# A change to a kernel

A Trainium2 kernel in Tile for eight cores. Each change is traced through the code before it is run; then its result is given, and at the end why.

## The inputs

From the reference program:

~~~python
kernel_name = 'mk_conv_attn_hybrid_d2_conv_nchw256_r4_57004c'
~~~

The reference program's inputs, by name, type and shape, before any split over the cores:

~~~text
x: bfloat16 [8, 64, 56, 56]
L0_conv_weight: bfloat16 [64, 576]
L1_attn_Wq: bfloat16 [64, 64]
L1_attn_bq: bfloat16 [64]
L1_attn_Wk: bfloat16 [64, 64]
L1_attn_bk: bfloat16 [64]
L1_attn_Wv: bfloat16 [64, 64]
L1_attn_bv: bfloat16 [64]
L1_ffn_gate_w: bfloat16 [64, 16]
L1_ffn_gate_b: bfloat16 [16]
L1_ffn_w1: bfloat16 [16, 64, 128]
L1_ffn_w2: bfloat16 [16, 64, 128]
L1_ffn_w3: bfloat16 [16, 128, 64]
~~~

## The kernel

This version passes the check below.

~~~python
import numpy as np
import concourse.bass as bass
from concourse import mybir
BF = mybir.dt.bfloat16
F32 = mybir.dt.float32
FH = mybir.dt.float16
I32 = mybir.dt.int32
U16 = mybir.dt.uint16
AF = mybir.ActivationFunctionType
ALU = mybir.AluOpType
AX = mybir.AxisListType
HW = 3136
NB = 7
QB = 448
NK = 25
TT_ = 112
E = 16
def input_shard_spec():
    return {"x": (("core_a", "core_b", "hbm"), None, None, None)}
def bc(ap, dim, n):
    u = ap.unsqueeze(dim)
    s = list(u.shape)
    s[dim] = n
    return u.broadcast_to(s)
def kernel(tc, ins, outs):
    nc = tc.nc
    V, S, G, P, Y = nc.vector, nc.scalar, nc.gpsimd, nc.tensor, nc.sync
    x = ins["x"][0].rearrange("c h w -> c (h w)")
    out = outs[0]
    ident_np = np.eye(128, dtype=np.float32)
    cent_np = np.zeros((128, 64), np.float32)
    cent_np[:64] = np.eye(64) - 1.0 / 64
    g4_np = np.zeros((128, 128), np.float32)
    for p in range(128):
        for m in range(128):
            if p // 4 == (m % 64) // 2:
                g4_np[p, m] = 0.25
    cf_np = np.concatenate([ident_np, g4_np], axis=1)
    cb_np = np.concatenate([ident_np, cent_np], axis=1)
    st_np = np.zeros((128, 64), np.float32)
    st_np[:64], st_np[64:] = np.eye(64), np.eye(64)
    cm_np = np.zeros((128, 65), np.float32)
    cm_np[:64, 0:64] = cent_np[:64]
    cm_np[:64, 64] = 1.0 / 64
    cb_np = np.concatenate([cb_np, st_np, cm_np], axis=1)
    cf_d = nc.inline_tensor(cf_np, name="cf_const")
    cb_d = nc.inline_tensor(cb_np, name="cb_const")
    ch_np, CH = consts16()
    ch_d = nc.inline_tensor(ch_np, name="ch_const")
    cr_np = np.zeros((128, 135), np.float32)
    for p in range(112):
        cr_np[p, p % 16:128:16] = 1
        cr_np[p, 128 + p // 16] = 1
    cr_d = nc.inline_tensor(cr_np, name="cr_const")
    from contextlib import ExitStack
    with ExitStack() as st:
        cst = st.enter_context(tc.sbuf_pool(name="cst", bufs=1))
        big = st.enter_context(tc.sbuf_pool(name="big", bufs=1))
        wk = st.enter_context(tc.sbuf_pool(name="wk", bufs=2))
        pS = st.enter_context(tc.psum_pool(name="ps_s", bufs=2))
        pU = st.enter_context(tc.psum_pool(name="ps_u", bufs=1))
        pM = st.enter_context(tc.psum_pool(name="ps_m", bufs=1))
        free, held = ["m0", "m1", "m2"], {}
        def bank(name, hold=False):
            tag = free.pop(0)
            tl = (pU if tag == "U" else pM).tile([128, 512], F32, name=name, tag=tag)
            if hold:
                held[id(tl)] = (tag, tl)
            else:
                free.append(tag)
            return tl
        def drop(tl):
            free.append(held.pop(id(tl))[0])
        def bank2(name):
            return pS.tile([128, 2, 512], F32, name=name, tag="sp")
        pst = ExitStack()
        pro = pst.enter_context(tc.sbuf_pool(name="pro", bufs=1))
        x128 = pro.tile([128, 1568], BF, name="x128")
        Y.dma_start(out=x128[:], in_=x.rearrange("c (t f) -> (c t) f", t=2))
        xr = big.tile([128, HW], BF, name="xr")
        cf = cst.tile([128, 256], F32, name="cf")
        G.dma_start(out=cf[:], in_=cf_d[:, :])
        cb = cst.tile([128, 321], BF, name="cb")
        G.dma_start(out=cb[:], in_=cb_d[:, :])
        cw = cst.tile([64, 576], BF, name="cw")
        S.dma_start(out=cw[:], in_=ins["L0_conv_weight"][:, :])
        identf, g4 = cf[:, 0:128], cf[:, 128:256]
        ident, cent = cb[:, 0:128], cb[0:64, 128:192]
        stk = cb[:, 192:256]
        centm = cb[0:64, 256:321]
        qkv = cst.tile([64, 3, 64], BF, name="qkv")
        for i, n in enumerate(("Wq", "Wk", "Wv")):
            Y.dma_start(out=qkv[:, i, :], in_=ins["L1_attn_" + n][:, :])
        bqv = cst.tile([64, 1], BF, name="bqv")
        Y.dma_start(out=bqv[:], in_=ins["L1_attn_bq"][:].unsqueeze(1))
        S.dma_start(out=xr[0:64, :], in_=x)
        Y.dma_start(out=xr[64:128, :], in_=x)
        warm = cst.tile([128, 512], BF, name="warm")
        V.memset(warm[:], 0.0)
        onesf = cst.tile([128, 1], F32, name="onesf")
        G.memset(onesf[:], 1.0)
        eps5 = cst.tile([128, 1], F32, name="eps5")
        G.memset(eps5[:], 1e-5)
        sq0 = cst.tile([128, 1], F32, name="sq0")
        S.activation(sq0[:], eps5[:], AF.Sqrt)
        xp = pro.tile([128, 58, 58], FH, name="xp")
        G.memset(xp[0:64, 0, :], 0.0)
        G.memset(xp[0:64, 57, :], 0.0)
        G.memset(xp[64:128, 56:58, :], 0.0)
        G.memset(xp[:, :, 0:1], 0.0)
        G.memset(xp[:, :, 57:58], 0.0)
        tT = big.tile([64, HW], FH, name="tT")
        xaug = big.tile([128, NK, 64], FH, name="xaug")
        G.memset(xaug[:, :, 63:64], 1.0)
        kT = big.tile([128, HW], FH, name="kT")
        qT = big.tile([128, HW], FH, name="qT")
        lq = cst.tile([64, 2, 64], FH, name="lq")
        waug = cst.tile([128, 66], F32, name="waug")
        wmn = cst.tile([128, 1], F32, name="wmn")
        G.memset(waug[:], 0.0)
        ch = cst.tile([128, ch_np.shape[1]], FH, name="ch")
        cr = cst.tile([128, 135], F32, name="cr")
        gw = cst.tile([128, E], BF, name="gw")
        gb = cst.tile([128, E], BF, name="gb")
        wpad = cst.tile([128, 2, E, 256], BF, name="wpad")
        w3d = cst.tile([128, E, 2, 64], BF, name="w3d")
        K = {n: ch[0:p_, o_:o_ + w_] for n, (p_, o_, w_) in CH.items()}
        PEe = mybir.EngineType.PE
        ms = ExitStack()
        ms.enter_context(tc.manual_schedule(engines={PEe, mybir.EngineType.Activation}))
        def heat(n, rhs):
            for _ in range(n):
                P.matmul(wb[:], warm[:, 0:128], rhs, start=True, stop=True)
        bst = cst.tile([128, 4, 6], F32, name="bst")
        for i in range(4):
            V.bn_stats(bst[:, i, :], x128[:, i * 392:(i + 1) * 392])
        mv = cst.tile([128, 2], F32, name="mv")
        V.bn_aggr(mv[:], bst[:].rearrange("p a b -> p (a b)"))
        V.scalar_tensor_tensor(mv[:, 1:2], mv[:, 0:1], mv[:, 0:1], mv[:, 1:2], op0=ALU.mult, op1=ALU.add)
        wb = bank("warm")
        heat(8, warm[:])
        cps = bank("cps")[:].bitcast(BF).rearrange("p (k o) -> p k o", o=64)
        cwv = cw[:].rearrange("o (c t) -> o c t", t=9)
        for kw in range(3):
            P.transpose(cps[0:64, kw, :], cwv[:, :, kw], ident[0:64, 0:64])
            P.transpose(cps[0:64, 3 + kw, :], cwv[:, :, 6 + kw], ident[0:64, 0:64])
            P.transpose(cps[64:128, kw, :], cwv[:, :, 3 + kw], ident[0:64, 0:64])
        gps = bank("gps")
        P.matmul(gps[:, 0:2], g4, mv[:], start=True, stop=True)
        cwt = cst.tile([128, 6, 64], BF, name="cwt")
        S.copy(cwt[0:64, :, :], cps[0:64, 0:6, :])
        S.copy(cwt[64:128, 0:3, :], cps[64:128, 0:3, :])
        gs = cst.tile([128, 2], F32, name="gs")
        V.tensor_copy(gs[:], gps[:, 0:2])
        gv = cst.tile([128, 4], F32, name="gv")
        V.scalar_tensor_tensor(gv[:, 0:1], gs[:, 0:1], gs[:, 0:1], gs[:, 1:2], op0=ALU.mult, op1=ALU.subtract)
        S.activation(gv[:, 1:2], gv[:, 0:1], AF.Sqrt, bias=eps5[:], scale=-1.0)
        V.reciprocal(gv[:, 2:3], gv[:, 1:2])
        V.scalar_tensor_tensor(gv[:, 3:4], gs[:, 0:1], -1.0, gv[:, 2:3], op0=ALU.mult, op1=ALU.mult)
        heat(7, xr[:, 0:512])
        xr3 = xr[:].rearrange("p (h w) -> p h w", h=56)
        cuts = [0, 17, 33, 49, 56]
        for s_ in range(4):
            lo, hi = cuts[s_], cuts[s_ + 1]
            V.tensor_scalar(xp[0:64, 1 + lo:1 + hi, 1:57], xr3[0:64, lo:hi], gv[0:64, 2:3], gv[0:64, 3:4], op0=ALU.mult, op1=ALU.add)
            if s_ < 2:
                S.activation(xp[64:128, lo:hi, 1:57], xr3[64:128, lo:hi], AF.Identity, scale=gv[64:128, 2:3], bias=gv[64:128, 3:4])
            else:
                V.tensor_scalar(xp[64:128, lo:hi, 1:57], xr3[64:128, lo:hi], gv[64:128, 2:3], gv[64:128, 3:4], op0=ALU.mult, op1=ALU.add)
        wqa = cst.tile([64, 64], F32, name="wqa")
        wka = cst.tile([64, 64], F32, name="wka")
        wva = cst.tile([64, 64], F32, name="wva")
        for dst, i in ((wqa, 0), (wka, 1), (wva, 2)):
            G.tensor_tensor(dst[:], qkv[:, i, :], qkv[:, i, 63:64].broadcast_to([64, 64]), op=ALU.subtract)
        G.tensor_copy(wqa[:, 63:64], bqv[:])
        wp = pU.tile([128, 512], F32, name="wp", tag="U")
        gm = [cst.tile([64, 64], F32, name=f"gm{i}") for i in range(4)]
        bnd = cst.tile([64, 2], F32, name="bnd")
        g4s = cst.tile([64, 64], F32, name="g4s")
        cv = cst.tile([64, 1], F32, name="cv")
        fl = cst.tile([1, 4], F32, name="fl")
        fli = cst.tile([1, 1], I32, name="fli")
        def bound():
            P.matmul(wp[0:64, 0:64], wqa[:], wka[:], start=True, stop=True)
            P.matmul(wp[0:64, 64:128], qkv[:, 0, :], qkv[:, 1, :], start=True, stop=True)
            P.matmul(wp[0:64, 320:321], qkv[:, 1, :], bqv[:], start=True, stop=True)
            V.tensor_scalar(lq[:], bc(wp[0:64, 0:64], 1, 2), 0.125, None, op0=ALU.mult)
            V.tensor_scalar(gm[0][:], wp[0:64, 64:128], 0.125, None, op0=ALU.mult)
            yield
            for i in range(3):
                P.matmul(wp[0:64, 128 + 64 * i:192 + 64 * i], gm[i][:], gm[i][:], start=True, stop=True)
                V.tensor_copy(gm[i + 1][:], wp[0:64, 128 + 64 * i:192 + 64 * i])
                yield
            V.tensor_tensor(g4s[:], gm[3][:], gm[3][:], op=ALU.mult)
            V.tensor_reduce(bnd[:, 0:1], g4s[:], axis=AX.X, op=ALU.add)
            V.tensor_scalar(cv[:], wp[0:64, 320:321], 0.125, None, op0=ALU.mult)
            V.tensor_tensor(bnd[:, 1:2], cv[:], cv[:], op=ALU.mult)
            yield
            P.matmul(wp[0:1, 322:324], onesf[0:64, :], bnd[:], start=True, stop=True)
            V.tensor_scalar(fl[:, 0:1], wp[0:1, 322:323], 0.0281, None, op0=ALU.is_le)
            V.tensor_scalar(fl[:, 1:2], wp[0:1, 323:324], 5.2, None, op0=ALU.is_le)
            V.tensor_tensor(fl[:, 2:3], fl[:, 0:1], fl[:, 1:2], op=ALU.mult)
            V.tensor_copy(fli[:], fl[:, 2:3])
            yield
            for g in range(2):
                P.matmul(wp[g * 64:(g + 1) * 64, 324:388], wva[:], identf[0:64, 0:64], start=True, stop=True)
            V.tensor_copy(waug[0:63, 0:64], wp[0:63, 324:388])
            V.tensor_copy(waug[64:127, 0:64], wp[64:127, 324:388])
            for g in (63, 127):
                G.dma_start(out=waug[g:g + 1, 0:64], in_=ins["L1_attn_bv"][:].unsqueeze(0))
                Y.dma_start(out=waug[g:g + 1, 64:65], in_=cf[0:1, 0:1])
        bnd_ = bound()
        ngs = [2, 2, 2, 1]
        kks = [[(7 * s_ + i, 128 if 7 * s_ + i < 24 else 64) for i in range(7 if s_ < 3 else 4)] for s_ in range(4)]
        cpt, xct, kpt, vst = {}, {}, {}, {}
        def conv(s_):
            cp = cpt[s_] = bank("cp") if s_ < 3 else bank2("cp")[:, 0, :]
            for k in range(6):
                for g in range(ngs[s_]):
                    b = 2 * s_ + g
                    o = cp[g * 64:(g + 1) * 64, 0:QB]
                    if k < 3:
                        P.matmul(o, cwt[:, k, :], xp[:, 8 * b:8 * b + 8, k:k + 56], start=(k == 0), stop=False)
                    else:
                        P.matmul(o, cwt[0:64, k, :], xp[0:64, 8 * b + 2:8 * b + 10, k - 3:k - 3 + 56], start=False, stop=(k == 5))
            for g in range(ngs[s_]):
                b = 2 * s_ + g
                if g == 0:
                    V.tensor_copy(tT[:, b * QB:(b + 1) * QB], cp[0:64, 0:QB])
                else:
                    S.copy(tT[:, b * QB:(b + 1) * QB], cp[64:128, 0:QB])
        def center(s_):
            xct[s_] = bank("xc")[:, 0:QB].rearrange("p (i c) -> p i c", c=64)
            for i, (k, m) in enumerate(kks[s_]):
                P.matmul(xct[s_][0:m, i, :], xr[0:64, k * 128:k * 128 + m], cent, start=True, stop=False)
                P.matmul(xct[s_][0:m, i, :], tT[:, k * 128:k * 128 + m], cent, start=False, stop=True)
        def spans(s_):
            return [(0, 7, 128)] if s_ < 3 else [(0, 3, 128), (3, 4, 64)]
        def norm_a(s_):
            vst[s_] = wk.tile([128, 3, 7], F32, name="vs")
            sq = wk.tile([128, 7, 64], F32, name="sq")
            for i0, i1, m in spans(s_):
                S.activation(sq[0:m, i0:i1, :], xct[s_][0:m, i0:i1, :], AF.Square)
                V.tensor_reduce(vst[s_][0:m, 0, i0:i1], sq[0:m, i0:i1, :], axis=AX.X, op=ALU.add)
        def norm_b(s_):
            vs = vst[s_]
            for i0, i1, m in spans(s_):
                S.activation(vs[0:m, 1, i0:i1], vs[0:m, 0, i0:i1], AF.Sqrt, bias=eps5[0:m, :], scale=1.0 / 64)
                V.reciprocal(vs[0:m, 2, i0:i1], vs[0:m, 1, i0:i1])
                V.tensor_tensor(xaug[0:m, 7 * s_ + i0:7 * s_ + i1, 0:63], xct[s_][0:m, i0:i1, 0:63],
                                bc(vs[0:m, 2, i0:i1], 2, 63), op=ALU.mult)
        def keys(s_):
            kp = bank2("kp")
            for i, (k, m) in enumerate(kks[s_]):
                for g in range(2):
                    P.matmul(kp[g * 64:(g + 1) * 64, i // 4, (i % 4) * 128:(i % 4) * 128 + m], xaug[0:m, k, :], ident[0:m, 0:m], start=True, stop=True)
            c0 = 896 * s_
            c1 = 512 if s_ < 3 else QB
            V.tensor_copy(kT[:, c0:c0 + c1], kp[:, 0, 0:c1])
            if s_ < 3:
                S.copy(kT[:, c0 + 512:c0 + 896], kp[:, 1, 0:384])
        def query(s_):
            qp = bank2("qp")
            for g in range(ngs[s_]):
                b = 2 * s_ + g
                P.matmul(qp[:, g, 0:QB], lq[:].rearrange('c t d -> c (t d)'), kT[0:64, b * QB:(b + 1) * QB], start=True, stop=True)
                if g == 0 or s_ < 2:
                    S.copy(qT[:, b * QB:(b + 1) * QB], qp[:, g, 0:QB])
                else:
                    V.tensor_copy(qT[:, b * QB:(b + 1) * QB], qp[:, g, 0:QB])
        def loads():
            G.memset(wpad[64:128, 0, :, :], 0.0)
            wz = G.memset(wpad[0:64, 1, :, :], 0.0)
            with tc.issue_after(getattr(wz, "ins", wz)):
                G.dma_start(out=ch[:], in_=ch_d[:, :])
                G.dma_start(out=cr[:], in_=cr_d[:, :])
            V.tensor_copy(wpad[0:64, 0, 0, 0:256:128], gv[0:64, 2:4])
            V.tensor_copy(wpad[64:128, 1, 0, 0:256:128], gv[64:128, 2:4])
            V.tensor_copy(w3d[:, 0, :, 0], gv[:, 2:4])
            Y.dma_start(out=gw[0:64, :], in_=ins["L1_ffn_gate_w"][:, :])
            Y.dma_start(out=gw[64:128, :], in_=ins["L1_ffn_gate_w"][:, :])
            Y.dma_start(out=gb[:], in_=ins["L1_ffn_gate_b"][:].partition_broadcast(128))
            for g in range(2):
                for j, n in enumerate(("w1", "w2")):
                    Y.dma_start(out=wpad[g * 64:(g + 1) * 64, g, :, j * 128:(j + 1) * 128],
                                in_=ins["L1_ffn_" + n][:, :, :].rearrange("e c h -> c e h"))
            for g in range(2):
                Y.dma_start(out=w3d[:, :, g, :], in_=ins["L1_ffn_w3"][:, :, :].rearrange("e h o -> h e o"))
        nx = lambda: next(bnd_, None)
        conv(0); nx()
        conv(1); nx()
        center(0); norm_a(0)
        conv(2); norm_b(0); loads(); nx()
        center(1); norm_a(1)
        conv(3); nx()
        norm_b(1)
        keys(0)
        center(2); norm_a(2); nx()
        query(0)
        norm_b(2)
        keys(1)
        center(3); norm_a(3); nx()
        query(1)
        norm_b(3)
        S.activation(sq0[0:64, :], vst[3][0:64, 1, 3:4], AF.Exp)
        keys(2); nx()
        query(2)
        keys(3)
        query(3)
        safe = nc.values_load(fli[0:1, 0:1], min_val=0, max_val=1)
        ms.close()
        def row_max(k0, m):
            qs = lambda p1: qT[0:p1, bass.ds(k0, m)]
            mx = wk.tile([128, NB], F32, name="mx")
            for b in range(NB):
                rp = bank("rp")[:, 0:QB]
                P.matmul(rp[0:m], qs(64), kT[0:64, b * QB:(b + 1) * QB], start=True, stop=True)
                V.tensor_reduce(mx[0:m, b:b + 1], rp[0:m], axis=AX.X, op=ALU.max)
            nm = wk.tile([128, 128], FH, name="nm")
            V.memset(nm[:], 0.0)
            for c in (63, 127):
                V.tensor_reduce(nm[0:m, c:c + 1], mx[0:m, :], axis=AX.X, op=ALU.max, negate=True)
            rq = bank("rq")
            P.matmul(rq[:, 0:m], nm[0:m, :], ident[0:m, 0:m], start=True, stop=True)
            V.tensor_tensor(qs(128), qs(128), rq[:, 0:m], op=ALU.add)
        with tc.If(safe == 0):
            with tc.For_i(0, 24, 1) as k_:
                row_max(k_ * 128, 128)
            row_max(24 * 128, 64)
        V.tensor_reduce(wmn[:], waug[:, 0:64], axis=AX.X, op=ALU.add)
        V.tensor_scalar(waug[:, 65:66], wmn[:], 1.0 / 64, None, op0=ALU.mult)
        V.tensor_scalar(waug[:, 0:64], waug[:, 0:64], waug[:, 65:66], None, op0=ALU.subtract)
        pst.close()
        oall = big.tile([64, HW], BF, name="oall")
        every = big.tile([64, 8, HW], BF, name="every")
        ov = out[:, :, :, :].rearrange("b c h w -> c b (h w)")
        clock = [0]
        def publish(q0, n, last):
            e_ = every[:, :, q0:q0 + n]
            while clock[0]:
                yield 0.3
            clock[0] = 1
            with tc.collective(replica_groups=[list(range(8))], shared_outs=[e_], sems=1) as cc:
                (recv,) = cc.sems
                cc.remote_dma_broadcast_einops(e_, oall[:, q0:q0 + n], remote_sem=recv, repeat="R p f -> S p R f")
                if not last:
                    yield 4.0
                cc.wait_inc(recv, 16, acquire=[e_])
            clock[0] = 0
            Y.dma_start(out=ov[:, :, q0:q0 + n], in_=e_)
        with tc.sbuf_pool(name="ex", bufs=6) as exp_pool, tc.sbuf_pool(name="sbp", bufs=2) as sbp:
            queue, att, live = [], [True], []
            now = [0.0]
            def mm(o, lhsT, rhs, dyn=False, **kw):
                n = 1
                for d_ in o.shape[1:]:
                    n *= d_
                now[0] += 0.11 if dyn else 0.02 + n * (0.00045 if att[0] else 0.0006)
                P.matmul(o, lhsT, rhs, **kw)
            dve = [0.0]
            class Paced:
                def __getattr__(self, name):
                    f = getattr(nc.vector, name)
                    def call(*a, **kw):
                        n = 0
                        for ap in a[:2]:
                            if hasattr(ap, "shape"):
                                m_ = 1
                                for d_ in ap.shape[1:]:
                                    m_ *= d_
                                n = max(n, m_)
                        dve[0] = max(dve[0], now[0]) + 0.08 + n * 0.00105
                        return f(*a, **kw)
                    return call
            V = Paced()
            def step(ent):
                try:
                    ent[1] = now[0] + (next(ent[0]) or 0.0)
                except StopIteration:
                    queue.remove(ent)
            def tick():
                for ent in list(queue):
                    if ent[1] <= now[0] + 0.05 and dve[0] <= now[0] + 0.8:
                        step(ent)
            def drain():
                while queue:
                    ready = [e_ for e_ in queue if e_[1] <= now[0] + 0.01]
                    if not ready:
                        now[0] = min(e_[1] for e_ in queue)
                        continue
                    for ent in ready:
                        for _ in range(ent[2]):
                            if ent in queue and ent[1] <= now[0] + 0.01:
                                step(ent)
            units = [(b, k) for b in range(NB) for k in range(13)]
            U_, ub_ = {}, {}
            pend, live_u = [], [None]
            def scores(b, kp_):
                n = 2 if kp_ < 12 else 1
                m = 128 if kp_ < 12 else 64
                sp = bank2("sp")
                for a in range(n):
                    k = 2 * kp_ + a
                    P.matmul(sp[0:m, a, 0:QB], kT[a * 64:(a + 1) * 64, k * 128:k * 128 + m],
                             qT[a * 64:(a + 1) * 64, b * QB:(b + 1) * QB], start=True, stop=True)
                return sp
            def expo(kp_, sp):
                n = 2 if kp_ < 12 else 1
                m = 128 if kp_ < 12 else 64
                pe = exp_pool.tile([128, 2, QB], BF, name="pe")
                S.activation(pe[0:m, 0:n, :], sp[0:m, 0:n, 0:QB], AF.Exp)
                return pe
            def av(b, kp_, pe):
                if kp_ == 0:
                    U_[b] = pU.tile([128, 512], F32, name="U", tag="U")
                n = 2 if kp_ < 12 else 1
                m = 128 if kp_ < 12 else 64
                for a in range(n):
                    k = 2 * kp_ + a
                    P.matmul(U_[b][a * 64:(a + 1) * 64, 0:QB], xaug[0:m, k, :], pe[0:m, a, :],
                             start=(k < 2), stop=(k >= 23))
                live_u[0] = b if kp_ < 12 else None
                if kp_ == 12:
                    ub_[b] = wk.tile([128, QB], F32, name="ub")
                    V.tensor_copy(ub_[b][:], U_[b][:, 0:QB])
                    done(b)
            def post(b, sb, off):
                ub = ub_[b]
                yield 1.2
                ob = bank("O")
                O = ob[0:TT_, 0:264].rearrange("p (i d) -> p i d", i=4)
                for i in range(4):
                    mm(O[:, i, :], ub[:, i * TT_:(i + 1) * TT_], waug[:], start=True, stop=True)
                tkb = bank("tk")
                tk = tkb[0:TT_, 0:260].rearrange("p (i d) -> p i d", i=4)
                for i in range(4):
                    k = 4 * b + i
                    mm(tk[:, i, :], xr[0:64, k * TT_:(k + 1) * TT_], centm, start=True, stop=False)
                    mm(tk[:, i, :], tT[:, k * TT_:(k + 1) * TT_], centm, start=False, stop=True)
                rd = wk.tile([TT_, 4], F32, name="rd")
                V.reciprocal(rd[:], O[:, :, 64])
                t2 = wk.tile([TT_, 4, 64], F32, name="t2", bufs=3)
                V.tensor_tensor(t2[:], O[:, :, 0:64], bc(rd[:], 2, 64), op=ALU.mult)
                m2 = wk.tile([TT_, 4], F32, name="m2")
                V.tensor_tensor(m2[:], O[:, :, 65], rd[:], op=ALU.mult)
                V.tensor_tensor(t2[:], t2[:], tk[:, :, 0:64], op=ALU.add)
                V.tensor_tensor(m2[:], m2[:], tk[:, :, 64], op=ALU.add)
                xn = wk.tile([TT_, 4, 2, 64], BF, name="xn")
                V.tensor_copy(xn[:, :, 0, :], t2[:])
                V.tensor_tensor(xn[:, :, 1, :], t2[:], xn[:, :, 0, :], op=ALU.subtract)
                yield 1.4
                sq = wk.tile([TT_, 4, 64], F32, name="sq2")
                S.activation(sq[:], t2[:], AF.Square, scale=0.125)
                yield 0.8
                while len(free) < 2:
                    yield 0.3
                xlp = bank("xlp", True)
                for i in range(4):
                    mm(xlp[:, i * TT_:(i + 1) * TT_], xn[:, i, :, :].rearrange("p a c -> p (a c)"), ident[0:TT_, 0:TT_], start=True, stop=True)
                G.tensor_tensor(sb["t2b"][:, off:off + 4, :], t2[:], bc(m2[:], 2, 64), op=ALU.add)
                v2 = wk.tile([TT_, 4], F32, name="v2")
                V.tensor_reduce(v2[:], sq[:], axis=AX.X, op=ALU.add)
                rs = rsqrt(V, G, wk, v2[:], 1e-5, TT_, 4)
                xh = wk.tile([TT_, 4, 64], FH, name="xh")
                G.tensor_tensor(xh[:], t2[:], bc(rs[:], 2, 64), op=ALU.mult)
                yield 0.5
                xTl = wk.tile([128, QB], BF, name="xTl")
                S.copy(xTl[:], xlp[:, 0:QB])
                drop(xlp)
                yield 1.2
                lb = bank("lp")
                lp = lb[0:TT_, 0:64].rearrange("p (i e) -> p i e", i=4)
                for i in range(4):
                    mm(lp[:, i, :], xTl[:, i * TT_:(i + 1) * TT_], gw[:], start=True, stop=True)
                lg = wk.tile([TT_, 4, E], F32, name="lg")
                V.tensor_tensor(lg[:], lp, bc(rs[:], 2, E), op=ALU.mult)
                V.tensor_tensor(lg[:], lg[:], bc(gb[0:TT_, :], 1, 4), op=ALU.add)
                for i in range(4):
                    V.max(sb["m8"][:, off + i, :], lg[:, i, :])
                yield 0.5
                for i in range(4):
                    V.max_index(sb["mi"][:, off + i, :], sb["m8"][:, off + i, :], lg[:, i, :])
                sb["posts"] += 1
                yield 2.0
                xtp = bank("xtp")
                for i in range(4):
                    for g in range(2):
                        mm(xtp[g * 64:(g + 1) * 64, i * TT_:(i + 1) * TT_], xh[:, i, :], ident[0:TT_, 0:TT_], start=True, stop=True)
                V.tensor_copy(sb["xT"][:, off * TT_:(off + 4) * TT_], xtp[:, 0:QB])
            def experts(sb, nt, q0):
                while sb["posts"] < sb["nb"] or sum(live) > 1:
                    yield 0.3
                live.append(1)
                yield 0.6
                nch = sb["nch"]
                hc = nch // 2
                fcol = sb["fcol"]
                rcol = sb["rcol"]
                t = lambda nm, sh, dt_=F32: sbp.tile(sh, dt_, name=nm)
                ef = t("ef", [TT_, 2, nt])
                V.tensor_copy(ef[:], sb["mi"][:, :, 0:2].rearrange("p i r -> p r i"))
                dl = t("dl", [TT_, 2, nt])
                V.tensor_tensor(dl[:, 0, :], sb["m8"][:, :, 1], sb["m8"][:, :, 0], op=ALU.subtract)
                oh = t("oh", [TT_, 2, nt, E], FH)
                io16 = K["io64"][0:TT_, 0:E].unsqueeze(1).unsqueeze(1).broadcast_to([TT_, 2, nt, E])
                V.tensor_tensor(oh[:], io16, bc(ef[:], 3, E), op=ALU.is_equal)
                m12 = t("m12", [TT_, nt, E], FH)
                V.tensor_tensor(m12[:], oh[:, 0], oh[:, 1], op=ALU.add)
                yield 1.3
                S.activation(dl[:, 1, :], dl[:, 0, :], AF.Tanh, scale=0.5)
                d16 = t("d16", [TT_, 2, nt], FH)
                V.tensor_scalar(d16[:, 0, :], dl[:, 1, :], -0.25, 0.25, op0=ALU.mult, op1=ALU.add)
                V.tensor_scalar(d16[:, 1, :], dl[:, 1, :], 0.25, 0.25, op0=ALU.mult, op1=ALU.add)
                cb_ = bank("cnt")
                for i in range(nt):
                    mm(cb_[0:E, 0:1], m12[:, i, :], K["ones"][0:TT_, 0:1], start=(i == 0), stop=(i == nt - 1))
                yield 0.5
                ct = t("ct", [E, 1])
                V.tensor_copy(ct[:], cb_[0:E, 0:1])
                cc_ = t("cc_", [E, 14])
                V.tensor_scalar(cc_[:], K["th"][0:E, 0:14], ct[:, 0:1], None, op0=ALU.is_lt)
                ce = t("ce", [E, 2])
                V.tensor_reduce(ce[:, 0:1], cc_[:], axis=AX.X, op=ALU.add)
                ceb = t("ceb", [E, 128], FH)
                V.tensor_scalar(ceb[:], K["ones"][0:E, :], ce[:, 0:1], None, op0=ALU.mult)
                yield 1.2
                while len(free) < 2:
                    yield 0.3
                rb = bank("rank", True)
                rp = rb[0:TT_, 0:nt * E]
                m12f = m12[:].rearrange("p i e -> p (i e)")
                mm(rp, K["tri"], m12f, start=True, stop=False, skip_group_check=True)
                for d_ in range(1, nt):
                    mm(rb[0:TT_, d_ * E:nt * E], K["ones"][0:TT_, 0:TT_], m12f[:, 0:(nt - d_) * E], start=False, stop=False, skip_group_check=True)
                mm(rp, ceb[:, 0:TT_], K["su64"][:, 0:nt * E], start=False, stop=True, skip_group_check=True)
                ib = bank("incl")
                mm(ib[0:E, 0:1], K["ui"], ceb[:, 0:1], start=True, stop=True)
                V.tensor_copy(ce[:, 1:2], ib[0:E, 0:1])
                gm_ = t("gm_", [E, 48], FH)
                V.tensor_scalar(gm_[:, 0:nch], K["io64"][0:E, 0:nch], ce[:, 1:2], None, op0=ALU.is_ge)
                yield 0.6
                tm = t("tm", [TT_, 2, nt, E])
                V.tensor_tensor(tm[:], oh[:], bc(rp.rearrange("p (i e) -> p i e", i=nt), 1, 2), op=ALU.mult)
                drop(rb)
                pos = t("pos", [TT_, 2, nt])
                V.tensor_reduce(pos[:], tm[:], axis=AX.X, op=ALU.add)
                yield 0.8
                ib = bank("cnum")
                mm(ib[0:1, 64:64 + nch], K["ones"][0:E, 0:1], gm_[:, 0:nch], start=True, stop=True, skip_group_check=True)
                eid = t("eid", [1, 48], I32)
                V.tensor_scalar(eid[:, 0:nch], ib[0:1, 64:64 + nch], 15.0, 0.0, op0=ALU.min, op1=ALU.max)
                pi = t("pi", [TT_, 3, 2 * nt], I32)
                V.tensor_copy(pi[:, 0, :], pos[:].rearrange("p r i -> p (r i)"))
                V.tensor_scalar(pi[:, 1, :], pi[:, 0, :], 63, None, op0=ALU.bitwise_and)
                V.tensor_scalar(pi[:, 2, :], pi[:, 0, :], 6, None, op0=ALU.arith_shift_right)
                pf = t("pf", [TT_, 2, 2 * nt])
                V.tensor_copy(pf[:], pi[:, 1:3, :])
                ne = 2 * nt
                yield 0.7
                A = t("A", [TT_, ne, 64], FH)
                for r in range(2):
                    if r:
                        yield 0.6
                    V.tensor_tensor(A[:, r * nt:(r + 1) * nt, :], bc(K["io64"][0:TT_, :], 1, nt), bc(pf[:, 0, r * nt:(r + 1) * nt], 2, 64), op=ALU.is_equal)
                yield 0.6
                B = t("B", [TT_, ne, 48], FH)
                V.tensor_tensor(B[:, :, 0:nch], bc(K["io64"][0:TT_, 0:nch], 1, ne), bc(pf[:, 1, :], 2, nch), op=ALU.is_equal)
                tk = K["tok"][0:TT_, 0:nt].unsqueeze(1).unsqueeze(3).broadcast_to([TT_, 2, nt, nch])
                (G if att[0] else V).tensor_tensor(B[:, :, 0:nch].rearrange("p (r i) n -> p r i n", r=2), B[:, :, 0:nch].rearrange("p (r i) n -> p r i n", r=2), tk, op=ALU.mult)
                R = t("R", [TT_, 2, nt, 7])
                V.tensor_tensor(R[:], bc(pos[:], 3, 7), cr[0:TT_, 128:135].unsqueeze(1).unsqueeze(1).broadcast_to([TT_, 2, nt, 7]), op=ALU.mult)
                yield 3.0 if nt > 4 else 2.0
                tb = bank("tokp")
                for j in range(ne):
                    mm(tb[0:64, 0:nch], A[:, j, :], B[:, j, 0:nch], start=(j == 0), stop=(j == ne - 1))
                tks = t("tks", [64, 48], FH)
                V.memset(tks[:, nch:48], 0.0)
                V.tensor_copy(tks[:, 0:nch], tb[0:64, 0:nch])
                yield 0.9
                fb = bank("fidx")
                fv = fb[:, 0:192].rearrange("p (n a) -> p a n", a=4)
                for a in range(4):
                    mm(fv[:, a, :], K["rep"][:, a * 128:(a + 1) * 128], tks[:], start=True, stop=True)
                fi = t("fi", [128, fcol], U16)
                V.tensor_copy(fi[0:64, :], fb[0:64, 0:fcol])
                V.tensor_copy(fi[64:128, :], fb[64:128, hc * 4:hc * 4 + fcol])
                rbk = bank("ridx")
                mm(rbk[:, 0:ne * 7], cr[0:TT_, 0:128], R[:].rearrange("p r i c -> p (r i c)"), start=True, stop=True)
                ri = t("ri", [128, rcol], U16)
                V.memset(ri[:, nt * 7:rcol], 0)
                V.tensor_copy(ri[0:64, 0:nt * 7], rbk[0:64, 0:nt * 7])
                V.tensor_copy(ri[64:128, 0:nt * 7], rbk[64:128, nt * 7:ne * 7])
                xg = t("xg", [128, fcol * 16], BF)
                for c in range(0, fcol, 60):
                    w = min(60, fcol - c)
                    G.indirect_copy(xg[:, c * 16:(c + w) * 16], sb["xT"][:, :], fi[:, c:c + w], i_know_this_is_slow=True)
                db = bank("dTp")
                mm(db[0:ne, 0:TT_], d16[:].rearrange("p r i -> p (r i)"), ident[0:TT_, 0:TT_], start=True, stop=True)
                dT = t("dT", [ne, TT_], FH)
                V.tensor_copy(dT[:], db[0:ne, 0:TT_])
                yield 4.0 if nt > 4 else 3.0
                ys = t("ys", [128, nch * 64], BF)
                def up(c0, n):
                    if att[0]:
                        while len(free) < 2:
                            yield 0.3
                        hb = bank("h", True)
                        hv = hb[:].rearrange("p (a n) -> p a n", a=2)
                    else:
                        hb = hv = bank2("h")
                    for c in range(c0, c0 + n):
                        if (c - c0) % 4 == 0:
                            m = min(4, c0 + n - c)
                            _, ev = nc.values_load_multi_w_load_instructions(
                                eid[0:1, c:c + m], engines=[PEe], min_val=0, max_val=15,
                                skip_runtime_bounds_check_because="clamped to [0, 15] by the vector engine when it is written")
                            evs.extend(ev)
                        j = c - c0
                        x0 = (c % hc) * 64
                        for a in range(2):
                            mm(hv[:, a, j * 64:(j + 1) * 64],
                                     wpad[:, c // hc, bass.ds(evs[c], 1), a * 128:(a + 1) * 128].rearrange("p e h -> p (e h)"),
                                     xg[:, x0:x0 + 64], dyn=True, start=True, stop=True)
                        if j % 2 == 1:
                            yield 0
                    hd.append((hv, c0, n, id(hb) in held, hb))
                def mid():
                    hv, c0, n, tanh, hb = hd.pop(0)
                    w = n * 64
                    h_ = wk.tile([128, 512], BF, name="h_", bufs=5)
                    th = wk.tile([128, 512], BF, name="th")
                    if tanh:
                        S.activation(th[:, 0:w], hv[:, 0, 0:w], AF.Tanh, scale=0.5)
                        u = wk.tile([128, 256], BF, name="u")
                        V.scalar_tensor_tensor(u[:, 0:w], th[:, 0:w], 1.0, hv[:, 0, 0:w], op0=ALU.add, op1=ALU.mult)
                        V.tensor_tensor(h_[:, 0:w], u[:, 0:w], hv[:, 1, 0:w], op=ALU.mult)
                        drop(hb)
                    else:
                        S.activation(th[:, 0:w], hv[:, 0, 0:w], AF.Silu)
                        V.scalar_tensor_tensor(h_[:, 0:w], th[:, 0:w], 2.0, hv[:, 1, 0:w], op0=ALU.mult, op1=ALU.mult)
                    md.append((h_, c0, n))
                def down():
                    yb = bank("yb")
                    first, tot = md[0][1], 0
                    while md and tot + md[0][2] <= 8:
                        h_, c0, n = md.pop(0)
                        for j in range(n):
                            mm(yb[:, tot * 64:(tot + 1) * 64], w3d[:, bass.ds(evs[c0 + j], 1), :, :].rearrange("p e a o -> p (e a o)"),
                                     h_[:, j * 64:(j + 1) * 64], dyn=True, start=True, stop=True)
                            tot += 1
                    if att[0]:
                        V.tensor_copy(ys[:, first * 64:(first + tot) * 64], yb[:, 0:tot * 64])
                    else:
                        S.copy(ys[:, first * 64:(first + tot) * 64], yb[:, 0:tot * 64])
                hd, md, evs = [], [], []
                c0 = 0
                while c0 < nch or hd or md:
                    if md and (sum(m_[2] for m_ in md) > 8 or len(md) > 2 or c0 >= nch and not hd):
                        down()
                    if hd:
                        mid()
                    if c0 < nch:
                        n = min(4 if att[0] else 8, nch - c0)
                        yield from up(c0, n)
                        c0 += n
                    else:
                        yield 1.7
                yr = t("yr", [128, rcol * 16], BF)
                G.indirect_copy(yr[:], ys[:], ri[:], i_know_this_is_slow=True)
                yield 4.5 if nt > 4 else 2.4
                for h in range(nt // 4):
                    dbb = bank("dB")
                    for i in range(4):
                        k = 4 * h + i
                        mm(dbb[:, i * TT_:(i + 1) * TT_], K["sel%d" % nt][:, k * 128:(k + 1) * 128], dT[:], start=True, stop=True)
                    yd = wk.tile([128, QB], BF, name="yd")
                    V.tensor_tensor(yd[:], yr[:, h * QB:(h + 1) * QB], dbb[:, 0:QB], op=ALU.mult)
                    yield 1.0
                    fo = bank("fo")
                    mm(fo[0:64, 0:QB], stk, yd[:], start=True, stop=False, skip_group_check=True)
                    for i in range(4):
                        mm(fo[0:64, i * TT_:(i + 1) * TT_], sb["t2b"][:, 4 * h + i, :], ident[0:TT_, 0:TT_], start=False, stop=(i == 3), skip_group_check=True)
                    V.tensor_copy(oall[:, q0 + h * QB:q0 + (h + 1) * QB], fo[0:64, 0:QB])
                    yield 0
                live.pop()
                last = sb["last"] == NB - 1
                if not last:
                    yield 2.0
                yield from publish(q0, nt * TT_, last)
            def dense(sb, q0):
                while sb["posts"] < 1:
                    yield 0.3
                yield 0.6
                t = lambda nm, sh, dt_=F32: sbp.tile(sh, dt_, name=nm + "_d", bufs=1)
                ef = t("ef", [TT_, 2, 4])
                V.tensor_copy(ef[:], sb["mi"][:, :, 0:2].rearrange("p i r -> p r i"))
                dl = t("dl", [TT_, 2, 4])
                V.tensor_tensor(dl[:, 0, :], sb["m8"][:, :, 1], sb["m8"][:, :, 0], op=ALU.subtract)
                oh = t("oh", [TT_, 2, 4, E], FH)
                io16 = K["io64"][0:TT_, 0:E].unsqueeze(1).unsqueeze(1).broadcast_to([TT_, 2, 4, E])
                V.tensor_tensor(oh[:], io16, bc(ef[:], 3, E), op=ALU.is_equal)
                yield 1.0
                S.activation(dl[:, 1, :], dl[:, 0, :], AF.Tanh, scale=0.5)
                dd = t("dd", [TT_, 2, 4], FH)
                V.tensor_scalar(dd[:, 0, :], dl[:, 1, :], -0.5, 0.5, op0=ALU.mult, op1=ALU.add)
                V.tensor_scalar(dd[:, 1, :], dl[:, 1, :], 0.5, 0.5, op0=ALU.mult, op1=ALU.add)
                V.tensor_tensor(oh[:], oh[:], bc(dd[:], 3, E), op=ALU.mult)
                D = t("D", [TT_, 4, E], FH)
                V.tensor_tensor(D[:], oh[:, 0], oh[:, 1], op=ALU.add)
                yield 1.4
                db = bank("dps")
                for i in range(4):
                    mm(db[0:E, i * TT_:(i + 1) * TT_], D[:, i, :], ident[0:TT_, 0:TT_], start=True, stop=True)
                dT = t("dT", [128, QB], FH)
                G.memset(dT[:], 0.0)
                V.tensor_copy(dT[0:E, :], db[0:E, 0:QB])
                yield 0.8
                while att[0] or dlock[0] or len(free) < 3:
                    yield 0.3
                dlock[0] = 1
                acc = bank("acc", True)
                xT = sb["xT"]
                xd_, sl_, hh_ = {}, {}, {}
                for j in range(11):
                    if j < 8:
                        dbb = bank("dBd")
                        mm(dbb[:, 0:QB], sele[:, j * 128:(j + 1) * 128], dT[:], start=True, stop=True)
                        xd_[j] = exp_pool.tile([128, 2, QB], BF, name="xd", tag="pe")
                        V.tensor_tensor(xd_[j][:, 0, :], xT[:, :], dbb[:, 0:QB], op=ALU.mult)
                        h1 = bank2("h1")
                        for g in range(2):
                            mm(h1[:, g, 0:QB], wpad[g * 64:(g + 1) * 64, g, 2 * j + g, 0:128], xT[g * 64:(g + 1) * 64, :], start=True, stop=True)
                        sl_[j] = exp_pool.tile([128, 2, QB], BF, name="sl", tag="pe")
                        S.activation(sl_[j][:], h1[:, :, 0:QB], AF.Silu)
                    if 1 <= j < 9:
                        i = j - 1
                        hh_[i] = exp_pool.tile([128, 2, QB], BF, name="hh", tag="pe")
                        for g in range(2):
                            h2 = bank("h2")
                            mm(h2[:, 0:QB], wpad[g * 64:(g + 1) * 64, g, 2 * i + g, 128:256], xd_[i][g * 64:(g + 1) * 64, 0, :], start=True, stop=True)
                            V.tensor_tensor(hh_[i][:, g, :], sl_[i][:, g, :], h2[:, 0:QB], op=ALU.mult)
                    if 2 <= j < 10:
                        i = j - 2
                        for g in range(2):
                            mm(acc[g * 64:(g + 1) * 64, 0:QB], w3d[:, 2 * i + g, 0, :], hh_[i][:, g, :], start=(i == 0), stop=(i == 7))
                    for _ in range(6 if j >= 2 else 0):
                        mm(acc[:, QB:512], warm[:, 0:128], warm[:, 0:64], start=False, stop=False, skip_group_check=True)
                    yield 0.4
                yd = wk.tile([128, QB], BF, name="yd")
                S.copy(yd[:], acc[:, 0:QB])
                drop(acc)
                dlock[0] = 0
                yield 0.8
                fo = bank("fo")
                mm(fo[0:64, 0:QB], stk, yd[:], start=True, stop=False, skip_group_check=True)
                for i in range(4):
                    mm(fo[0:64, i * TT_:(i + 1) * TT_], sb["t2b"][:, i, :], ident[0:TT_, 0:TT_], start=False, stop=(i == 3), skip_group_check=True)
                V.tensor_copy(oall[:, q0:q0 + QB], fo[0:64, 0:QB])
                last = sb["last"] == NB - 1
                if not last:
                    yield 2.0
                yield from publish(q0, QB, last)
            dlock = [0]
            sele = ch[:, CH["sele"][1]:CH["sele"][1] + 1024]
            sbs, plan = {}, [(0, 1), (1, 2), (3, 2), (5, 1), (6, 1)]
            for b0, nb in plan:
                nt = 4 * nb
                N = nt * TT_
                nch = (2 * N + 16 * 63) // 64
                nch += nch % 2
                sb = dict(nch=nch, fcol=-(-nch * 2 // 3) * 3, rcol=-(-nt * 7 // 3) * 3, nt=nt, b0=b0, nb=nb, posts=0, last=b0 + nb - 1,
                          t2b=sbp.tile([TT_, nt, 64], BF, name="t2b", bufs=4), xT=sbp.tile([128, N], BF, name="xT", bufs=4),
                          m8=sbp.tile([TT_, nt, 8], F32, name="m8", bufs=4), mi=sbp.tile([TT_, nt, 8], mybir.dt.uint32, name="mi", bufs=4))
                for b in range(b0, b0 + nb):
                    sbs[b] = sb
            def pend_av():
                n = 0
                while pend and n < 4 and (n == 0 or pend[0][0] == b0_):
                    b0_ = pend[0][0]
                    av(*pend.pop(0))
                    n += 1
            def done(b):
                sb = sbs[b]
                queue.append([post(b, sb, 4 * (b - sb["b0"])), now[0], 1])
                if b == sb["last"]:
                    g_ = dense(sb, sb["b0"] * QB) if b >= 5 else experts(sb, sb["nt"], sb["b0"] * QB)
                    queue.append([g_, now[0], 1 if b >= 5 else 3])
            with tc.manual_schedule(engines={PEe, mybir.EngineType.Activation}):
                for i in range(0, len(units), 2):
                    t0 = now[0]
                    cur = [(b, k, scores(b, k)) for b, k in units[i:i + 2]]
                    cur = [(b, k, expo(k, sp)) for b, k, sp in cur]
                    now[0] += 0.6
                    tick()
                    pend_av()
                    if live_u[0] is not None:
                        for _ in range(5):
                            P.matmul(U_[live_u[0]][:, QB:512], warm[:, 0:128], warm[:, 0:64], start=False, stop=False, skip_group_check=True)
                    now[0] = max(now[0] + 0.6, t0 + 0.9)
                    pend.extend(cur)
                    tick()
                    now[0] = max(now[0], t0 + 1.75)
                while pend:
                    pend_av()
                att[0] = False
                free.insert(0, "U")
                drain()
def consts16():
    parts, table, col = [], {}, 0
    def add(name, arr):
        nonlocal col
        full = np.zeros((128, arr.shape[1]), np.float32)
        full[:arr.shape[0]] = arr
        parts.append(full)
        table[name] = (arr.shape[0], col, arr.shape[1])
        col += arr.shape[1]
    k, m = np.arange(112)[:, None], np.arange(112)[None]
    add("tri", (k < m).astype(np.float32))
    add("ones", np.ones((128, 128), np.float32))
    k, m = np.arange(16)[:, None], np.arange(16)[None]
    add("ui", (k <= m).astype(np.float32))
    add("su64", np.tile(64.0 * (k < m), (1, 8)))
    rep = np.zeros((64, 4, 128), np.float32)
    for a in range(4):
        for q in range(128):
            rep[16 * a + q % 16, a, q] = 1
    add("rep", rep.reshape(64, 512))
    add("io64", np.tile(np.arange(64, dtype=np.float32), (128, 1)))
    add("tok", np.arange(112)[:, None] + 112.0 * np.arange(8)[None])
    add("th", np.tile(64.0 * np.arange(14), (128, 1)))
    for nt in (4, 8):
        sel = np.zeros((2 * nt, nt, 128), np.float32)
        for r in range(2):
            for i in range(nt):
                sel[r * nt + i, i, r * 64:(r + 1) * 64] = 1
        add("sel%d" % nt, sel.reshape(2 * nt, nt * 128))
    sele = np.zeros((16, 8, 128), np.float32)
    for j in range(8):
        sele[2 * j, j, 0:64] = 1
        sele[2 * j + 1, j, 64:128] = 1
    add("sele", sele.reshape(16, 1024))
    return np.concatenate(parts, axis=1), table
def rsqrt(V, G, pool, var, eps, p, n):
    v = pool.tile([p, n], F32, name="rs_v")
    V.tensor_scalar(v[:], var, eps, None, op0=ALU.add)
    hi = pool.tile([p, n], I32, name="rs_i")
    V.tensor_scalar(hi[:], v[:].bitcast(I32), 1, None, op0=ALU.arith_shift_right)
    y = pool.tile([p, n], F32, name="rs_y")
    V.tensor_scalar(y[:].bitcast(I32), hi[:], -1.0, float(0x5F3759DF), op0=ALU.mult, op1=ALU.add)
    w = pool.tile([p, n], F32, name="rs_w")
    V.tensor_scalar(w[:], v[:], -0.5, None, op0=ALU.mult)
    a = pool.tile([p, n], F32, name="rs_a")
    for _ in range(2):
        V.tensor_tensor(a[:], y[:], y[:], op=ALU.mult)
        V.tensor_tensor(a[:], a[:], w[:], op=ALU.mult)
        V.scalar_tensor_tensor(y[:], a[:], 1.5, y[:], op0=ALU.add, op1=ALU.mult)
    return y
~~~

## The check

Each version is built for the chip and then run in the instruction-level simulator with its race detector on. The run must end, and the outputs must be finite and agree with the reference within bounds. A version can fail by a data race, a semaphore race, a deadlock, NaN or inf, wrong values, a read of memory that it has not written, or a refusal by the build. The simulator fills memory that was never written with NaN and refuses most reads of bytes that still belong to an earlier tile. Tile gives a tile its slot at its first write; tiles of one tag take their slots in the order in which the code first writes them, while other ready work may be reordered; a deadlock over slots is found when the kernel is built.

## Change 1, to the kernel above

~~~diff
--- before.py
+++ after.py
@@ -711,7 +711,7 @@
                 db = bank("dps")
                 for i in range(4):
                     mm(db[0:E, i * TT_:(i + 1) * TT_], D[:, i, :], ident[0:TT_, 0:TT_], start=True, stop=True)
-                dT = t("dT", [128, QB], FH)
+                dT = sbp.tile([128, QB], FH, name="dT_d", bufs=2)
                 G.memset(dT[:], 0.0)
                 V.tensor_copy(dT[0:E, :], db[0:E, 0:QB])
                 yield 0.8
@@ -762,7 +762,7 @@
                 yield from publish(q0, QB, last)
             dlock = [0]
             sele = ch[:, CH["sele"][1]:CH["sele"][1] + 1024]
-            sbs, plan = {}, [(0, 1), (1, 2), (3, 2), (5, 1), (6, 1)]
+            sbs, plan = {}, [(0, 1), (1, 1), (2, 2), (4, 1), (5, 1), (6, 1)]
             for b0, nb in plan:
                 nt = 4 * nb
                 N = nt * TT_
~~~

### Trace

1. Hunk 1: `dT` in `dense` becomes a direct `sbp.tile` with name `dT_d` and bufs 2 instead of 1, at 448 x 2 = 896 B per partition. Hunk 2: the plan gains a group: (0,1),(1,1),(2,2),(4,1),(5,1),(6,1). It touches `t2b`, `xT`, `m8`, `mi` (bufs=4), every tag used by `experts`, the PSUM tag `sp`, and the number of `publish` calls.

2. Space, in bytes with 32 B padding. cst is about 36288 and big 84736. wk is 28928 and ex 6 x 1792 = 10752. sbp is 2 x 18016 + 4 x 3328 + 1376 = 50720. The sum is 211424, and 896 more gives 212320. The Trainium skill (SBUF) gives about 208 KiB usable. The pool `pro` is closed before `ex` opens. It fits narrowly. The maximum nt is still 8, so no other tag grows.

3. Hunk 1 otherwise: `G.memset(dT[:], 0.0)` covers all 128 partitions, then `V.tensor_copy(dT[0:E, :], ...)` writes rows 0-15 before `sele` multiplies. Two slots only loosen dense(5) against dense(6).

4. Do six groups fit four `t2b`/`xT` slots? Group b=5 takes a slot once group 0 is finished, b=6 once group 1 is. Units per b are 13, two per trip; `done` falls near trips 7, 13, 20, 26, 33, 39 and after the loop. Each generator takes at most one step per `tick()`, two ticks per trip. A post needs about 5 trips and an nt=4 expert about 22 trips. Group 0 ends near trip 34, group 1 near 40. Post(5) writes after 39 and post(6) after 46, so the old reads are emitted earlier.

5. Expert scratch, bufs=2: `sum(live) > 1` admits two generators, and `live.pop()` follows the last read of `yr`, `dT`. Four generators pass through two slots in order. `h_` has 5: groups 0 and 1 run 12 ticks apart, so one has 3 waiting in `md` while the other has at most 2. That holds by a small margin.

6. Publishing: `while clock[0]` serialises six collectives, and the `every` slices are disjoint. Indices hold: nt=4 gives nch 30, fcol 60, rcol 30, the sizes that group 0 already used.

7. PSUM tag `sp` after attention. With `att[0]` false, `up` takes `hb = hv = bank2("h")`, one of two slots, and its reader is `mid()`, emitted only after the `up` has finished. Each `up` yields every second chunk, so its tile is unread at each of those yields. `dense` takes `h1 = bank2("h1")` as well. With one expert in `up`, that makes two tiles. How many experts are in `up` while dense runs?

8. Old plan: group (1,2) has its posts near trip 25 and `up` near 36-47, so it is nearly through when attention ends; only (3,2) has its `up` in `drain`. One expert tile plus one `h1` fit two slots.

9. New plan: (2,2) has its posts near trip 31 but waits for group 0 until about 34. About 11 trips of routing steps (yields 3.0 and 4.0 among them) put its `up` near 42-45. Of its 44 chunks, at least 28 remain for `drain`. Group (4,1) has posts near 38, starts near 40 when group 1 pops, and reaches `up` roughly 7 µs into `drain`.

10. Dense(5): `done` near 39, post near 44, routing until about 47; then `while att[0] or dlock[0] or len(free) < 3` opens early in `drain`. Its trips j=0..7 each take a `bank2("h1")`, around 2 µs per trip. A drain pass gives each expert three steps, 6 chunks. Group (2,2) needs five to eight passes, and (4,1) enters `up` around the third. So both hold an unread `h` tile while dense asks for a third.

11. What then? The first `h1` matmul waits for an `h` slot. Its release needs `mid()`, whose `S.activation(th...)` or `Silu` is emitted later. Under `tc.manual_schedule(engines={PEe, ...Activation})` both queues keep emission order: the remaining `up` matmuls stand behind `h1` on TensorE, and `mid`'s activation stands behind dense's `Silu` on ScalarE. The slot is never released. No held-bank test guards `bank2`.

12. Weighing: the space sum closes with about 500 B, and the four-slot tags close by emission order. The `sp` cycle rests on hand-estimated pacing, but the overlap spans several passes. Forecast: the build finds a slot deadlock among two experts' `h` tiles and dense's `h1`.

Verdict before the run: it deadlocks (chance of passing: 30 in 100).

### Result

The version passed the check.

## Why change 1 passed

A near version deadlocked:

~~~text
concourse.bass_interp.DeadlockException: Deadlock detected!
Tile dT_d_3330 (needed by I-3331, InstMemset from kernel.py::715) is waiting for a slot of tag 'dT_d' (without tag= or offset=, a tile's tag is its name) of pool 'sbp' (bufs=1); all of that tag's slots are held by dT_d_2968.
Tile h2_3374 (needed by I-3375, InstMatmult from kernel.py::359) is waiting for a slot of tag 'm1' of pool 'ps_m' (bufs=1); all of that tag's slots are held by dps_3325.
If the tiles on a line above must be live at the same time, raise bufs= for their tag or give some of them another tag.
[cut]
~~~

From that version to this one:

~~~diff
--- before.py
+++ after.py
@@ -712,5 +712,5 @@
                 for i in range(4):
                     mm(db[0:E, i * TT_:(i + 1) * TT_], D[:, i, :], ident[0:TT_, 0:TT_], start=True, stop=True)
-                dT = t("dT", [128, QB], FH)
+                dT = sbp.tile([128, QB], FH, name="dT_d", bufs=2)
                 G.memset(dT[:], 0.0)
                 V.tensor_copy(dT[0:E, :], db[0:E, 0:QB])
~~~

The easiest place to break is the overlap of `dense` for b=5 and b=6. Each group makes one `dT`, fills it by a memset and a copy, and the eight `dBd` matmuls of trips j=0 to 7 read it. The near version still made it with `t(...)`, which passes `bufs=1`.

Its message shows dT_d_3330 (I-3331, the memset) waiting on dT_d_2968, and h2_3374 waiting for `m1`, held by dps_3325. The code joins the two. `dps` is freed by `V.tensor_copy(dT[0:E, :], db[0:E, 0:QB])`, which follows the memset. The older `dT` is freed only by its last `dBd` matmul. TensorE is under `tc.manual_schedule`, so later `dBd` matmuls stand behind h2_3374. These are groups 5 and 6, though the cut message names no group: only `dense` makes a `dT_d`, and `done` calls it for `b >= 5` alone.

`dT = sbp.tile([128, QB], FH, name="dT_d", bufs=2)` gives the second group its own slot. The memset and copy run, `dps` releases `m1`, and `h2` proceeds. Only two groups use `dense`, so two slots suffice.

The starting kernel has `bufs=1` too. What protected it was likely the emission order under its five-group plan, with the older tile's reads emitted before the `m1` collision; no printed trace shows it.

The deciding rule, that a slot returns only after its tile's last access, comes from the code and message.

On a chip. No chip run of this version is shown, and a pass in the simulator leaves that open.

The trace in hindsight. Step 3 missed the deciding place: "Two slots only loosen dense(5) against dense(6)". It never asked what one slot would do under the new plan. Following `dps`, the memset, the copy and the next `h2` on one rotating `m` bank would have shown the cycle that the second slot removes.

Steps 10 and 11 went wrong on timing. A third `sp` tile behind two open `up` tiles would indeed be a cycle, but "So both hold an unread `h` tile while dense asks for a third" rested on estimated microseconds. `now`, `dve`, `tick()` and `drain()` are plain Python and fix the emission order; they had to be stepped exactly. The pass shows that this blocking overlap does not arise in the built order. Its exact margin is not run, and step 8's account of the old plan is equally unproved. The passing version keeps the unguarded `bank2` calls.

The sum in step 2 recounts: 211424 plus 896 is 212320, leaving about 500 B.

To carry over. When a change regroups work driven by a paced queue, check each `bufs=1` tile shared by two generators together with the PSUM bank that its writer must drain. Take overlaps from the pacing arithmetic, not from estimates.
